# A change to a kernel

A Trainium2 kernel in Tile for eight cores. Each change is traced through the code before it is run; then its result is given, and at the end why.

## The inputs

From the reference program:

~~~python
kernel_name = 'mk_seq_preln_d1_jaxref_r4_123956'
~~~

The reference program's inputs, by name, type and shape, before any split over the cores:

~~~text
L0_attn_hidden_states: bfloat16 [2, 2048, 256]
L0_attn_Wq: bfloat16 [256, 256]
L0_attn_bq: bfloat16 [256]
L0_attn_Wqa: bfloat16 [256, 16]
L0_attn_bqa: bfloat16 [16]
L0_attn_Wk: bfloat16 [256, 256]
L0_attn_bk: bfloat16 [256]
L0_attn_Wka: bfloat16 [256, 16]
L0_attn_bka: bfloat16 [16]
L0_attn_Wt: bfloat16 [256, 256]
L0_attn_bt: bfloat16 [256]
L0_ffn_norm_weight: bfloat16 [256]
L0_ffn_router_w: bfloat16 [8, 256]
L0_ffn_sw1: bfloat16 [256, 1024]
L0_ffn_sb1: bfloat16 [1024]
L0_ffn_sw2: bfloat16 [1024, 256]
L0_ffn_sb2: bfloat16 [256]
L0_ffn_ew1: bfloat16 [8, 256, 1024]
L0_ffn_eb1: bfloat16 [8, 1024]
L0_ffn_ew2: bfloat16 [8, 1024, 256]
L0_ffn_eb2: bfloat16 [8, 256]
~~~

## The kernel

This version passes the check below. Parts that the changes do not touch are left out, as marked.

~~~python
from contextlib import ExitStack
from concourse import mybir
from concourse.replica_groups import get_cc_xor_peer_info
import concourse.bass as bass
bf = mybir.dt.bfloat16
f32 = mybir.dt.float32
i16 = mybir.dt.int16
i32 = mybir.dt.int32
u32 = mybir.dt.uint32
ALU = mybir.AluOpType
ACT = mybir.ActivationFunctionType
AX = mybir.AxisListType
ENG = mybir.EngineType
def input_shard_spec():
    return {"L0_attn_hidden_states": ("core_a", ("core_b", "hbm"), None)}
def kernel(tc, ins, outs):
    nc = tc.nc
    out = outs[0]
    G = [list(range(8))]
    V, S, P, T = nc.vector, nc.scalar, nc.gpsimd, nc.tensor
    pid = V.partition_id()
    b4 = V.snap((pid // 4) * 4, min_val=0, max_val=4)
    x_in = ins["L0_attn_hidden_states"]
    def after(late, early):
        tc.add_manual_dep(late.ins, early.ins.name,
                          mybir.DependencyInfo(mybir.DependencyClass.Sync, mybir.DependencyReason.DATA), reason="pace")
    with ExitStack() as es:
        cp = es.enter_context(tc.sbuf_pool(name="const", bufs=1))
        wp = es.enter_context(tc.sbuf_pool(name="wts", bufs=1))
        sp = es.enter_context(tc.sbuf_pool(name="work", bufs=1))
        rp = es.enter_context(tc.sbuf_pool(name="rot", bufs=2))
# ... lines 32 to 34 left out
        psm = es.enter_context(tc.psum_pool(name="psm", bufs=2))
        es.enter_context(tc.manual_schedule(engines={ENG.PE, ENG.SP, ENG.DVE, ENG.Activation, ENG.Pool}))
        def mm(shape, dt=f32):
            return pmm.tile(shape, dt, name="mm", tag="mm")
        def sm(shape, dt=f32):
            return psm.tile(shape, dt, name="sm", tag="sm")
        def wt(name, shape):
            return wp.tile(shape, bf, name=name)
        bj = cp.tile([128, 9], f32, name="bj")
        V.memset(bj[:], 0.0)
        V.tensor_copy(bj[:, 8:9], bj[:, bass.ds(b4, 1)])
        kd = "(k p) n -> p k n"
        xb = sp.tile([128, 4, 256], bf, name="xb")
        xsrc = x_in[0].rearrange("(p a) d -> p a d", a=4)
        Wq, Wk, Wt_ = wt("Wq", [128, 2, 256]), wt("Wk", [128, 2, 256]), wt("Wt", [128, 2, 256])
        Wqa, Wka = wt("Wqa", [128, 2, 16]), wt("Wka", [128, 2, 16])
        nc.sync.dma_start(out=xb[:, 0:2], in_=xsrc[:, 0:2])
# ... lines 52 to 54 left out
        nc.sync.dma_start(out=Wk[:], in_=ins["L0_attn_Wk"][:, :].rearrange(kd, p=128))
        vecs = wt("vecs", [128, 4, 2])
        nc.sync.dma_start(out=Wka[:], in_=ins["L0_attn_Wka"][:, :].rearrange(kd, p=128))
        for i, n in enumerate(("L0_attn_bq", "L0_attn_bk", "L0_ffn_norm_weight", "L0_attn_bt")):
            nc.sync.dma_start(out=vecs[:, i], in_=ins[n][:].rearrange("(k p) -> p k", p=128))
        nc.sync.dma_start(out=Wt_[:], in_=ins["L0_attn_Wt"][:, :].rearrange(kd, p=128))
        rw, rows, sb2r = wt("rw", [8, 256]), wt("rows", [2, 256]), wt("sb2r", [1, 256])
        nc.sync.dma_start(out=rw[:], in_=ins["L0_ffn_router_w"][:, :])
        for i, n in enumerate(("L0_attn_bq", "L0_attn_bt")):
            nc.sync.dma_start(out=rows[i:i + 1, :], in_=ins[n][:].unsqueeze(0))
        nc.sync.dma_start(out=sb2r[:], in_=ins["L0_ffn_sb2"][:].unsqueeze(0))
        sb1, eb1, eb2 = wt("sb1", [128, 8]), wt("eb1", [128, 8, 8]), wt("eb2", [8, 256])
        sw1, sw2 = wt("sw1", [128, 2, 1024]), wt("sw2", [128, 8, 256])
        w2r = "(p m) n -> p m n"
        early = wp.tile([128, 4, 2048], bf, name="ew_early", tag="ew_early")
        ew1 = [early[:, 2 * e].rearrange("p (k n) -> p k n", k=2) for e in range(2)]
        ew2 = [early[:, 2 * e + 1].rearrange("p (m n) -> p m n", m=8) for e in range(2)]
        ew1 += [wt(f"ew1_{e}", [128, 2, 1024])[:] for e in range(2, 8)]
        ew2 += [wt(f"ew2_{e}", [128, 8, 256])[:] for e in range(2, 8)]
        def load_big(t, src, gate):
            after(nc.sync.dma_start(out=t, in_=src), gate)
        def load_expert(e, which, gate):
            if which == 1:
                load_big(ew1[e], ins["L0_ffn_ew1"][e].rearrange(kd, p=128), gate)
            else:
                load_big(ew2[e], ins["L0_ffn_ew2"][e].rearrange(w2r, m=8), gate)
        onesb = cp.tile([128, 128], bf, name="onesb")
        P.memset(onesb[:], 1.0)
        identb = cp.tile([128, 128], bf, name="identb")
        P.affine_select(out=identb[:], in_=onesb[:], compare_op=ALU.is_equal, fill=0.0, base=0,
                        pattern=[[-1, 128]], channel_multiplier=1)
        cneg = cp.tile([128, 256], bf, name="cneg")
        P.memset(cneg[:], -1.0 / 256.0)
        Cm = cp.tile([128, 2, 256], bf, name="Cm")
        P.affine_select(out=Cm[:], in_=cneg[:].unsqueeze(1).to_broadcast([128, 2, 256]), compare_op=ALU.not_equal,
                        fill=255.0 / 256.0, base=0, pattern=[[128, 2], [-1, 256]], channel_multiplier=1)
        expo = cp.tile([128, 4], f32, name="expo")
        P.memset(expo[:], -0.5)
        onesf = cp.tile([128, 128], f32, name="onesf")
        P.memset(onesf[:], 1.0)
        warm = cp.tile([128, 1], f32, name="warm")
        S.activation(warm[:], onesb[:, 0:1], ACT.Exp)
        st = sp.tile([128, 4, 6], f32, name="st")
        mv = sp.tile([128, 4, 2], f32, name="mv")
        rs1 = sp.tile([128, 4], f32, name="rs1")
        xT = sp.tile([128, 2, 512], bf, name="xT")
        def tr_w(W):
            pt = mm([128, 2, 256], bf)
            for ki in range(2):
                for ko in range(2):
                    T.transpose(pt[:, ko, ki * 128:(ki + 1) * 128], W[:, ki, ko * 128:(ko + 1) * 128], identb[:])
            return pt
        def center(W, transposed):
            pt = mm([128, 2, 256])
            for j in range(2):
                for k in range(2):
                    if transposed:
                        T.matmul(pt[:, j], lhsT=W[:, k, j * 128:(j + 1) * 128], rhs=Cm[:, k], start=(k == 0), stop=(k == 1))
                    else:
                        T.matmul(pt[:, j], lhsT=Cm[:, k, j * 128:(j + 1) * 128], rhs=W[:, k], start=(k == 0), stop=(k == 1))
            return pt
        def wtile(name):
            return wp.tile([128, 2, 256], bf, name=name)
        def proj(Wc, a, pt):
            for k in range(2):
                T.matmul(pt[:], lhsT=xT[:, k, a * 128:(a + 1) * 128], rhs=Wc[:, k], start=(k == 0), stop=(k == 1))
        def stats(a):
            V.bn_stats(out=st[:, a], in_=xb[:, a])
            V.bn_aggr(out=mv[:, a], in_=st[:, a])
        def xT_half(h):
            pt = mm([128, 2, 256], bf)
            for a in range(2):
                for k in range(2):
                    T.transpose(pt[:, k, a * 128:(a + 1) * 128], xb[:, 2 * h + a, k * 128:(k + 1) * 128], identb[:])
            return pt
        def warm_pe(n):
            pt = mm([128, 128])
            for _ in range(n):
                T.matmul(pt[:], lhsT=onesb[:], rhs=onesb[:], start=True, stop=True)
# ... lines 134 to 140 left out
        ve1 = sp.tile([128, 4], f32, name="ve1")
        def bn(a):
            V.bn_stats(out=st[:, a], in_=xb[:, a])
        def ag(a):
            V.bn_aggr(out=mv[:, a], in_=st[:, a])
# ... lines 146 to 153 left out
        V.tensor_scalar(out=ve1[:], in0=mv[:, :, 1], scalar1=1e-5, scalar2=None, op0=ALU.add)
        P.tensor_tensor(out=rs1[:], in0=ve1[:], in1=expo[:], op=ALU.pow)
        V.tensor_copy(xT[:, :, 256:512], p1[:])
        hm0 = cp.tile([128, 2, 16], f32, name="hm0")
        hm = cp.tile([128, 2, 16], f32, name="hm")
        P.affine_select(out=hm0[:], in_=onesf[:, :32].rearrange("p (k h) -> p k h", k=2), compare_op=ALU.is_ge, fill=0.0, base=0,
                        pattern=[[128, 2], [-16, 16]], channel_multiplier=1)
        P.affine_select(out=hm[:], in_=hm0[:], compare_op=ALU.is_ge, fill=0.0, base=15,
                        pattern=[[-128, 2], [16, 16]], channel_multiplier=-1)
# ... lines 163 to 167 left out
        Wqq = sp.tile([128, 2, 16], bf, name="Wqq")
        V.tensor_scalar(out=Wqq[:], in0=pf[:], scalar1=0.25, scalar2=None, op0=ALU.mult)
        pWqc = center(Wq, False)
        Wqc = wtile("Wqc")
        S.copy(Wqc[:], pWqc[:])
        triu = cp.tile([128, 128], bf, name="triu")
        P.affine_select(out=triu[:], in_=onesb[:], compare_op=ALU.is_gt, fill=0.0, base=0,
                        pattern=[[1, 128]], channel_multiplier=-1)
        iot = cp.tile([128, 1024], i16, name="iot")
        P.iota(iot[:], pattern=[[1, 1024]], base=0, channel_multiplier=0)
        io8 = cp.tile([128, 8, 8], f32, name="io8")
        P.iota(io8[:], pattern=[[0, 8], [1, 8]], base=0, channel_multiplier=0, allow_small_or_imprecise_dtypes=True)
        def score_mm(LT, W):
            ps = sm([128, 4, 16])
            for a in range(4):
                for k in range(2):
                    T.matmul(ps[:, a], lhsT=LT[:, k, a * 128:(a + 1) * 128], rhs=W[:, k], start=(k == 0), stop=(k == 1))
            return ps
        def b4h(ap):
            return ap.unsqueeze(1).to_broadcast([128, 4, 16])
        def soft_max(ps, tag, fill1, fill2, fill3):
            sc = sp.tile([128, 4, 16], f32, name="sc" + tag)
            V.tensor_tensor(out=sc[:], in0=ps[:], in1=rs1[:].unsqueeze(2).to_broadcast([128, 4, 16]), op=ALU.mult)
            m16 = sp.tile([128, 16], bf, name="m16" + tag)
            V.tensor_reduce(out=m16[:], in_=sc[:].rearrange("p a h -> p h a"), axis=AX.X, op=ALU.max)
            pT = sm([16, 128], bf)
            T.transpose(pT[:], m16[:], identb[:])
            fill1()
            nm = sp.tile([16, 1], f32, name="nm" + tag)
            V.tensor_reduce(out=nm[:], in_=pT[:], axis=AX.X, op=ALU.max, negate=True)
            mb = sp.tile([16, 128], bf, name="mb" + tag)
            V.tensor_scalar(out=mb[:], in0=onesb[:16, :], scalar1=nm[:], scalar2=None, op0=ALU.mult)
            pa = sm([128, 2, 3, 16])
            T.matmul(pa[:, :, 2], lhsT=mb[:], rhs=identb[:16, :16].unsqueeze(1).to_broadcast([16, 2, 16]), start=True, stop=True)
            fill2()
            d = sp.tile([128, 4, 16], f32, name="d" + tag)
            V.tensor_tensor(out=d[:], in0=sc[:], in1=b4h(pa[:, 0, 2]), op=ALU.add)
            E = sp.tile([128, 4, 16], bf, name="E" + tag)
            S.activation(E[:], d[:], ACT.Exp)
            fill3()
            return E, pa
        def pool_send(E, pa, tok, tag):
# ... lines 210 to 214 left out
            t = sp.tile([128, 2, 3, 16], f32, name="t" + tag)
            V.tensor_tensor(out=t[:], in0=pa[:], in1=hm[:].unsqueeze(2).to_broadcast([128, 2, 3, 16]), op=ALU.mult)
            pay = sp.tile([128, 6], f32, name="pay" + tag)
            V.tensor_reduce(out=pay[:], in_=t[:].rearrange("p k j h -> p (k j) h"), axis=AX.X, op=ALU.add)
            al = sp.tile([128, 8, 6], f32, name="al" + tag)
            with tc.collective(replica_groups=G, shared_outs=[al[:]], sems=1) as cc:
                (recv,) = cc.sems
                inc = cc.remote_dma_broadcast_einops(al[:], pay[:], remote_sem=recv, repeat="R p f -> S p R f")
                cc.wait_inc(recv, inc, acquire=[al[:]])
            return al
        def combine(al, tag, scale=None):
            my = al[:, bass.ds(b4, 4), :].rearrange("p r (k j) -> p r k j", k=2)
            M = sp.tile([128, 2], f32, name="M" + tag)
            first = V.tensor_reduce(out=M[:], in_=my[:, :, :, 2].rearrange("p r k -> p k r"), axis=AX.X, op=ALU.min)
            F = sp.tile([128, 4, 2], f32, name="F" + tag)
            V.tensor_tensor(out=F[:], in0=M[:].unsqueeze(1).to_broadcast([128, 4, 2]), in1=my[:, :, :, 2], op=ALU.subtract)
            F2 = sp.tile([128, 4, 2], f32, name="F2" + tag)
            S.activation(F2[:], F[:], ACT.Exp)
            W = sp.tile([128, 4, 2, 2], f32, name="W" + tag)
            V.tensor_tensor(out=W[:], in0=my[:, :, :, 0:2], in1=F2[:].unsqueeze(3).to_broadcast([128, 4, 2, 2]), op=ALU.mult)
            R = sp.tile([128, 2, 2], f32, name="R" + tag)
            V.tensor_reduce(out=R[:], in_=W[:].rearrange("p r k j -> p k j r"), axis=AX.X, op=ALU.add)
            pr = sp.tile([128, 2], f32, name="pr" + tag)
            ri = sp.tile([128, 2], f32, name="ri" + tag)
            V.reciprocal(ri[:], R[:, :, 1])
            num = R[:, :, 0]
            if scale is not None:
                u = sp.tile([128, 2], f32, name="u" + tag)
                V.tensor_tensor(out=u[:], in0=num, in1=scale[:], op=ALU.mult)
                num = u[:]
            pr = sp.tile([128, 2], f32, name="pr" + tag)
            V.tensor_tensor(out=pr[:], in0=num, in1=ri[:], op=ALU.mult)
            return pr, first
        Qt = sp.tile([128, 4, 256], bf, name="Qt")
        Kt = sp.tile([128, 4, 256], bf, name="Kt")
        Wkc = wtile("Wkc")
        def evac_tok(eng, dst, a, pt):
            if eng is S:
                S.activation(dst[:, a], pt[:], ACT.Copy, scale=rs1[:, a:a + 1])
            else:
                V.tensor_scalar(out=dst[:, a], in0=pt[:], scalar1=rs1[:, a:a + 1], scalar2=None, op0=ALU.mult)
        ps = score_mm(xT, Wqq)
        pWkc = center(Wk, False)
        S.copy(Wkc[:], pWkc[:])
        def tok_tile(Wc, dst, a, eng):
            pt = mm([128, 256])
            proj(Wc, a, pt)
            return lambda: evac_tok(eng, dst, a, pt)
        late = []
        def fq1():
            tok_tile(Wqc, Qt, 0, S)()
        def fq2():
            late.append(tok_tile(Wqc, Qt, 1, S))
            late.append(tok_tile(Wqc, Qt, 2, V))
            late.append(tok_tile(Wqc, Qt, 3, S))
        def fq3():
            for f in late:
                f()
        Eq, paq = soft_max(ps, "q", fq1, fq2, fq3)
        alq = pool_send(Eq, paq, Qt, "q")
        vecf = cp.tile([128, 4, 2], f32, name="vecf")
        V.tensor_copy(vecf[:], vecs[:])
        Wka25 = sp.tile([128, 2, 16], f32, name="Wka25")
        V.tensor_scalar(out=Wka25[:], in0=Wka[:], scalar1=0.25, scalar2=None, op0=ALU.mult)
        Wkab = sp.tile([128, 2, 16], f32, name="Wkab")
        V.tensor_tensor(out=Wkab[:], in0=Wka25[:], in1=vecf[:, 0].unsqueeze(2).to_broadcast([128, 2, 16]), op=ALU.mult)
        kT = sp.tile([128, 2, 512], bf, name="kT")
# ... lines 282 to 287 left out
        after(nc.sync.dma_start(out=sb1[:], in_=ins["L0_ffn_sb1"][:].rearrange("(p m) -> p m", m=8)), g1)
        after(nc.sync.dma_start(out=eb2[:], in_=ins["L0_ffn_eb2"][:, :]), g1)
        load_big(sw1[:], ins["L0_ffn_sw1"][:, :].rearrange(kd, p=128), g1)
        load_big(sw2[:], ins["L0_ffn_sw2"][:, :].rearrange(w2r, m=8), g1)
        Wa = sp.tile([128, 2, 16], bf, name="Wa")
# ... lines 293 to 296 left out
        qT = sp.tile([128, 2, 512], bf, name="qT")
        def q_transposed(k):
            pt = mm([128, 512], bf)
            for a in range(4):
                T.transpose(pt[:, a * 128:(a + 1) * 128], Qt[:, a, k * 128:(k + 1) * 128], identb[:])
            S.activation(qT[:, k], pt[:], ACT.Identity, bias=vecf[:, 0, k:k + 1])
        q_transposed(0)
        ps = score_mm(kT, Wa)
        pq = sp.tile([128, 2], f32, name="pq")
        V.tensor_tensor(out=pq[:], in0=pr1[:], in1=vecf[:, 0], op=ALU.add)
        bkq = sp.tile([128, 2], f32, name="bkq")
        x1p = [pacc.tile([128, 2, 256], f32, name=f"x1p{h}") for h in range(2)]
        def x1(a):
            return x1p[a // 2][:, a % 2]
        def acc_mm(a, lhsT, rhs, start=False, stop=False):
            T.matmul(x1(a), lhsT=lhsT, rhs=rhs, start=start, stop=stop, skip_group_check=True)
        q_transposed(1)
        def fk1():
            for a in (0, 1):
                acc_mm(a, identb[:], xb[:, a], start=(a % 2 == 0))
        def fk2():
            for a in (2, 3):
                acc_mm(a, identb[:], xb[:, a], start=(a % 2 == 0))
            acc_mm(0, identb[:], Qt[:, 0])
        def fk3():
            V.tensor_tensor(out=bkq[:], in0=pq[:], in1=vecf[:, 1], op=ALU.mult)
        Ek, pak = soft_max(ps, "k", fk1, fk2, fk3)
        alk = pool_send(Ek, pak, Kt, "k")
        sb1f = cp.tile([128, 8], f32, name="sb1f")
        P.tensor_copy(sb1f[:], sb1[:])
        eoS = []
        for i in range(2):
            t = sp.tile([128, 2, 512], bf, name=f"eoS{i}")
# ... lines 330 to 337 left out
        Rf = sp.tile([128, 2, 8], f32, name="Rf")
        V.tensor_tensor(out=Rf[:], in0=prw[:], in1=vecf[:, 2].unsqueeze(2).to_broadcast([128, 2, 8]), op=ALU.mult)
        def split(dst, src):
            V.tensor_copy(dst[:, :, 0:8], src)
            V.tensor_tensor(out=dst[:, :, 8:16], in0=src, in1=dst[:, :, 0:8], op=ALU.subtract)
        RH = sp.tile([128, 2, 16], bf, name="RH")
        split(RH, Rf[:])
        for a in range(4):
            if a:
                acc_mm(a, identb[:], Qt[:, a])
            acc_mm(a, onesb[0:2, :], rows[:])
        p = tr_w(Wq)
        def hl_mm(dst, l0, l1, W):
            for i, (k, o) in enumerate(((0, 0), (1, 0), (0, 8), (1, 8))):
                T.matmul(dst, lhsT=(l0, l1)[k], rhs=W[:, k, o:o + 8], start=(i == 0), stop=(i == 3))
        pwr = sm([128, 2, 8])
        for j in range(2):
            hl_mm(pwr[:, j], WtT[:, 0, j * 128:(j + 1) * 128], WtT[:, 1, j * 128:(j + 1) * 128], RH)
        warm_pe(8)
        def s48(name):
            return sp.tile([128, 4, 8], f32, name=name)
        def s4(name):
            return sp.tile([128, 4], f32, name=name)
        def bc(ap):
            return ap.unsqueeze(2).to_broadcast([128, 4, 8])
        def be(ap):
            return ap.unsqueeze(1).to_broadcast([128, 4, 8])
        pr2, g2 = combine(alk, "k", pq)
        S.copy(WqT[:], p[:])
        load_expert(0, 1, g2)
        after(nc.sync.dma_start(out=eb1[:], in_=ins["L0_ffn_eb1"][:, :].rearrange("e (p m) -> p e m", m=8)), g2)
# ... lines 369 to 372 left out
        pk = sp.tile([128, 2], f32, name="pk")
        V.tensor_tensor(out=pk[:], in0=pr2[:], in1=bkq[:], op=ALU.add)
        Wts = sp.tile([128, 2, 256], bf, name="Wts")
        for k in range(2):
            V.tensor_scalar(out=Wts[:, k], in0=Wt_[:, k], scalar1=pk[:, k:k + 1], scalar2=None, op0=ALU.mult)
        WtR = sp.tile([128, 2, 8], f32, name="WtR")
        V.tensor_copy(WtR[:], pwr[:])
        bqb = sp.tile([128, 2, 128], bf, name="bqb")
        btb = sp.tile([128, 2, 128], bf, name="btb")
# ... lines 382 to 384 left out
        RHm = sp.tile([128, 2, 8], f32, name="RHm")
        for k in range(2):
            V.scalar_tensor_tensor(out=RHm[:, k], in0=WtR[:, k], scalar=pk[:, k:k + 1], in1=Rf[:, k], op0=ALU.mult, op1=ALU.add)
        RM = sp.tile([128, 2, 16], bf, name="RM")
        def x1_tile(a):
            for k in range(2):
                acc_mm(a, qT[:, k, a * 128:(a + 1) * 128], Wts[:, k], stop=(k == 1))
        for a in range(4):
            x1_tile(a)
        st2 = sp.tile([128, 4, 6], f32, name="st2")
        mv2 = sp.tile([128, 4, 2], f32, name="mv2")
        fr, nb2, ve2 = s4("fr"), s4("nb2"), s4("ve2")
        hh = sp.tile([128, 4, 256], bf, name="hh")
        nT = sp.tile([128, 2, 512], bf, name="nT")
        def bn2(a):
            V.bn_stats(out=st2[:, a], in_=x1(a))
        def ag2(a):
            V.bn_aggr(out=mv2[:, a], in_=st2[:, a])
        def pow2(h):
            hs = slice(2 * h, 2 * h + 2)
            V.tensor_scalar(out=ve2[:, hs], in0=mv2[:, hs, 1], scalar1=1.0 + 1e-8, scalar2=1e-13, op0=ALU.mult, op1=ALU.add)
            P.tensor_tensor(out=fr[:, hs], in0=ve2[:, hs], in1=expo[:, hs], op=ALU.pow)
        def ln2_apply(h):
            hs = slice(2 * h, 2 * h + 2)
            V.scalar_tensor_tensor(out=nb2[:, hs], in0=mv2[:, hs, 0], scalar=-1.0, in1=fr[:, hs], op0=ALU.mult, op1=ALU.mult)
            a = 2 * h
            V.tensor_scalar(out=hh[:, a], in0=x1(a), scalar1=mv2[:, a, 0:1], scalar2=fr[:, a:a + 1],
                            op0=ALU.subtract, op1=ALU.mult)
            a = 2 * h + 1
            S.activation(hh[:, a], x1(a), ACT.Identity, scale=fr[:, a:a + 1], bias=nb2[:, a:a + 1])
            pt = mm([128, 2, 256], bf)
            for a in range(2):
                for k in range(2):
                    T.transpose(pt[:, k, a * 128:(a + 1) * 128], hh[:, 2 * h + a, k * 128:(k + 1) * 128], identb[:])
            return pt
        def ln2_evac(h, pt):
            V.tensor_scalar(out=nT[:, 0, h * 256:(h + 1) * 256], in0=pt[:, 0], scalar1=vecf[:, 2, 0:1], scalar2=None, op0=ALU.mult)
            S.activation(nT[:, 1, h * 256:(h + 1) * 256], pt[:, 1], ACT.Copy, scale=vecf[:, 2, 1:2])
        bn2(0)
        bn2(1)
        ag2(0)
        ag2(1)
        bn2(2)
        pow2(0)
        bn2(3)
        ag2(2)
        ag2(3)
        split(RM, RHm[:])
        pow2(1)
        pb = sm([128, 6, 8])
        for a in range(4):
            sl = slice(a * 128, (a + 1) * 128)
            hl_mm(pb[:, a], xT[:, 0, sl], xT[:, 1, sl], RH)
        hl_mm(pb[:, 4], onesb[:], onesb[:], RH)
        hl_mm(pb[:, 5], btb[:, 0], btb[:, 1], RH)
        pg_ = sm([128, 3, 8])
        for j in range(2):
            hl_mm(pg_[:, j], WqT[:, 0, j * 128:(j + 1) * 128], WqT[:, 1, j * 128:(j + 1) * 128], RM)
        hl_mm(pg_[:, 2], bqb[:, 0], bqb[:, 1], RM)
        GM = sp.tile([128, 2, 16], bf, name="GM")
        csb = sp.tile([128, 2, 8], f32, name="csb")
        base = s48("base")
        pt0 = ln2_apply(0)
        split(GM, pg_[:, 0:2])
        pt1 = ln2_apply(1)
        ln2_evac(0, pt0)
        V.tensor_copy(csb[:], pb[:, 4:6])
        V.tensor_tensor(out=base[:], in0=pb[:, 0:4], in1=be(csb[:, 1]), op=ALU.add)
        V.tensor_tensor(out=base[:], in0=base[:], in1=be(pg_[:, 2]), op=ALU.add)
        pl = sm([128, 5, 8])
        hl_mm(pl[:, 4], onesb[:], onesb[:], GM)
        for a in range(4):
            sl = slice(a * 128, (a + 1) * 128)
            hl_mm(pl[:, a], xT[:, 0, sl], xT[:, 1, sl], GM)
        ln2_evac(1, pt1)
        lg, lgm, lm2, cg = s48("lg"), s48("lgm"), s48("lm2"), sp.tile([128, 8], f32, name="cg")
        V.tensor_copy(cg[:], pl[:, 4])
        V.tensor_tensor(out=lm2[:], in0=be(csb[:, 0]), in1=bc(mv2[:, :, 0]), op=ALU.mult)
        V.tensor_tensor(out=lgm[:], in0=be(cg[:]), in1=bc(mv[:, :, 0]), op=ALU.mult)
        V.tensor_tensor(out=lm2[:], in0=base[:], in1=lm2[:], op=ALU.subtract)
        V.tensor_tensor(out=lg[:], in0=pl[:, 0:4], in1=lgm[:], op=ALU.subtract)
        V.tensor_tensor(out=lg[:], in0=lg[:], in1=bc(rs1[:]), op=ALU.mult)
        V.tensor_tensor(out=lg[:], in0=lg[:], in1=lm2[:], op=ALU.add)
        V.tensor_tensor(out=lg[:], in0=lg[:], in1=bc(fr[:]), op=ALU.mult)
        gsh = sp.tile([128, 8, 512], bf, name="gsh")
        def shared1(m, eng):
            ph = mm([128, 512])
            for k in range(2):
                T.matmul(ph[:], lhsT=sw1[:, k, m::8], rhs=nT[:, k], start=(k == 0), stop=(k == 1))
            if eng is S:
                S.activation(gsh[:, m], ph[:], ACT.Relu, bias=sb1f[:, m:m + 1])
            else:
                V.tensor_scalar(out=gsh[:, m], in0=ph[:], scalar1=sb1f[:, m:m + 1], scalar2=0.0, op0=ALU.add, op1=ALU.max)
        def shared2(a):
            for m in range(8):
                acc_mm(a, gsh[:, m, a * 128:(a + 1) * 128], sw2[:, m])
            acc_mm(a, onesb[0:1, :], sb2r[:])
        shared1(0, S)
        ex, pr = s48("ex"), s48("pr")
        S.activation(ex[:], lg[:], ACT.Exp, scale=-1.0)
        V.tensor_scalar(out=ex[:], in0=ex[:], scalar1=1.0, scalar2=None, op0=ALU.add)
        V.reciprocal(pr[:], ex[:])
        mx8 = s48("mx8")
        ix8 = sp.tile([128, 4, 8], u32, name="ix8")
        for a in range(4):
            V.max(out=mx8[:, a], in_=pr[:, a])
        for a in range(4):
            V.max_index(out=ix8[:, a], in_max=mx8[:, a], in_values=pr[:, a])
        ixf = sp.tile([128, 4, 2], f32, name="ixf")
        V.tensor_copy(ixf[:], ix8[:, :, 0:2])
        oh = sp.tile([128, 4, 2, 8], f32, name="oh")
        V.tensor_tensor(out=oh[:], in0=io8[:].rearrange("p (a t) e -> p a t e", a=4),
                        in1=ixf[:].unsqueeze(3).to_broadcast([128, 4, 2, 8]), op=ALU.is_equal)
        mask = sp.tile([128, 4, 8], bf, name="mask")
        V.tensor_tensor(out=mask[:], in0=oh[:, :, 0], in1=oh[:, :, 1], op=ALU.add)
        for m in range(1, 8):
            shared1(m, S)
        pe2 = sm([128, 2, 8], bf)
        for k in range(2):
            T.transpose(pe2[:, k], eb2[:, k * 128:(k + 1) * 128], identb[:8, :8])
        eb2T = sp.tile([128, 2, 8], f32, name="eb2T")
        prk = sm([128, 5, 8])
        for a in range(4):
            T.matmul(prk[:, 4], lhsT=onesb[:], rhs=mask[:, a], start=(a == 0), stop=(a == 3))
# ... lines 509 to 512 left out
        V.tensor_scalar(out=mb_[:], in0=mask[:], scalar1=1024.0, scalar2=-1024.0, op0=ALU.mult, op1=ALU.add)
        ci = sp.tile([1, 8], i32, name="ci")
        V.tensor_scalar(out=ci[:], in0=prk[0:1, 4], scalar1=1.0, scalar2=512.0, op0=ALU.max, op1=ALU.min)
        V.tensor_tensor(out=rk[:], in0=prk[:, 0:4], in1=mb_[:], op=ALU.add)
        cnt = sp.tile([128, 8], f32, name="cnt")
# ... lines 518 to 521 left out
        eb1f = cp.tile([128, 8, 8], f32, name="eb1f")
        P.tensor_copy(eb1f[:], eb1[:])
        shared2(0)
        inc_ = sp.tile([128, 8], f32, name="inc_")
        V.tensor_tensor_scan(out=inc_[:], data0=onesf[:, :8], data1=cnt[:], initial=0.0, op0=ALU.mult, op1=ALU.add)
        off = sp.tile([128, 8], f32, name="off")
        V.tensor_tensor(out=off[:], in0=inc_[:], in1=cnt[:], op=ALU.subtract)
        oi = sp.tile([1, 8], i32, name="oi")
# ... lines 530 to 534 left out
        for nm, eng in (("T", T), ("S", S), ("V", V)):
            sh[nm] = [eng.shape_register(e) for e in range(8)]
            for q in range(2):
                eng.move_shape(sh[nm][4 * q:4 * q + 4], [[(1, n_e[e])] for e in range(4 * q, 4 * q + 4)])
        def dyn(nm, e, ap):
            return ap.shape_from_register(sh[nm][e])
        xga = {}
        Pes = {}
        def build(e):
            Pe = rp.tile([128, 4, 512], bf, name="Pe")
            for a in range(4):
                V.tensor_scalar(out=dyn("V", e, Pe[:, a]), in0=dyn("V", e, iot[:, 0:512]), scalar1=rk[:, a, e:e + 1], scalar2=None, op0=ALU.is_equal)
            Pes[e] = Pe
        def gather(e):
            xga[e] = r4.tile([128, 2, 512], bf, name="xga")
            for k in range(2):
                pg = mm([128, 512])
                for a in range(4):
                    T.matmul(dyn("T", e, pg[:]), lhsT=hh[:, a, k * 128:(k + 1) * 128], rhs=dyn("T", e, Pes[e][:, a]), start=(a == 0), stop=(a == 3))
                S.activation(dyn("S", e, xga[e][:, k]), dyn("S", e, pg[:]), ACT.Copy, scale=vecf[:, 2, k:k + 1])
        build(0)
        shared2(1)
        gather(0)
        build(1)
        shared2(2)
        gather(1)
        _, o_e = nc.values_load_multi_w_load_instructions(oi[0:1, :], engines=[ENG.DVE], min_val=0, max_val=1024,
                                                          skip_runtime_bounds_check_because=why)
        V.tensor_tensor(out=rank[:], in0=rank[:], in1=be(off[:]), op=ALU.add)
        pos, wgt = [], []
        den = s4("den")
        V.tensor_tensor(out=den[:], in0=mx8[:, :, 0], in1=mx8[:, :, 1], op=ALU.add)
        V.tensor_scalar(out=den[:], in0=den[:], scalar1=1e-6, scalar2=None, op0=ALU.add)
# ... lines 568 to 577 left out
        Pw = sp.tile([128, 4, 1024], bf, name="Pw")
        Sm = sp.tile([128, 8, 512], bf, name="Sm")
        def onehots(a):
            t1 = r4.tile([128, 1024], bf, name="t1")
            t2 = r4.tile([128, 1024], bf, name="t2")
            V.tensor_scalar(out=t1[:], in0=iot[:], scalar1=pos[0][:, a:a + 1], scalar2=wgt[0][:, a:a + 1], op0=ALU.is_equal, op1=ALU.mult)
            V.tensor_scalar(out=t2[:], in0=iot[:], scalar1=pos[1][:, a:a + 1], scalar2=wgt[1][:, a:a + 1], op0=ALU.is_equal, op1=ALU.mult)
            P.tensor_tensor(out=Pw[:, a], in0=t1[:], in1=t2[:], op=ALU.add)
        def sm_block(j, copy):
            pt = mm([128, 512], bf)
            for a in range(4):
                T.transpose(pt[:, a * 128:(a + 1) * 128], Pw[:, a, j * 128:(j + 1) * 128], identb[:])
            copy(Sm[:, j], pt[:])
        eoT = sp.tile([128, 2, 1536], bf, name="eoT")
        gs = {}
        def stage1(e):
            g = rp.tile([128, 8, 512], bf, name="g")
            for m in range(8):
                ph = mm([128, 512])
                for k in range(2):
                    T.matmul(dyn("T", e, ph[:]), lhsT=ew1[e][:, k, m::8], rhs=dyn("T", e, xga[e][:, k]), start=(k == 0), stop=(k == 1))
                if m % 2 == 0:
                    S.activation(dyn("S", e, g[:, m]), dyn("S", e, ph[:]), ACT.Relu, bias=eb1f[:, e, m:m + 1])
                else:
                    V.tensor_scalar(out=dyn("V", e, g[:, m]), in0=dyn("V", e, ph[:]), scalar1=eb1f[:, e, m:m + 1], scalar2=0.0, op0=ALU.add, op1=ALU.max)
            gs[e] = g
        def stage2(e):
            for k in range(2):
                po = sm([128, 512])
                for m in range(8):
                    T.matmul(dyn("T", e, po[:]), lhsT=ew2[e][:, m, k * 128:(k + 1) * 128], rhs=dyn("T", e, gs[e][:, m]), start=(m == 0), stop=(m == 7))
                S.activation(dyn("S", e, eoS[e % 2][:, k]), dyn("S", e, po[:]), ACT.Identity, bias=eb2T[:, k, e:e + 1])
        def pack(e):
            V.tensor_copy(eoT[:, :, bass.ds(o_e[e], 512)], eoS[e % 2][:])
        build(2)
        onehots(0)
        onehots(1)
        onehots(2)
        for e in range(8):
            stage1(e)
            if e == 0:
                onehots(3)
            if e >= 2:
                pack(e - 2)
            if e + 2 < 8:
                gather(e + 2)
            if e + 3 < 8:
                build(e + 3)
            if e:
                stage2(e - 1)
            if e == 3:
                ev = wp.tile([128, 4, 7, 256], bf, name="ev", tag="ew_early")
                P.memset(ev[:], 0.0)
            for j in {3: (0, 1), 4: (2, 3), 5: (4, 5), 6: (6, 7)}.get(e, ()):
                sm_block(j, V.tensor_copy)
        stage2(7)
        pack(6)
        pack(7)
        shared2(3)
        eo = sp.tile([128, 8, 256], bf, name="eo", tag="f4")
        for j in range(8):
            pt = mm([128, 256], bf)
            for k in range(2):
                T.transpose(pt[:, k * 128:(k + 1) * 128], eoT[:, k, j * 128:(j + 1) * 128], identb[:])
            (V.tensor_copy if j % 2 else S.copy)(eo[:, j], pt[:])
        of = out[:].flatten_outer_dims().rearrange("(r p a) d -> p r a d", r=8, p=128)
        order = (0, 2, 1, 3)
        obs = {}
        for a in order:
            for j in range(8):
                acc_mm(a, Sm[:, j, a * 128:(a + 1) * 128], eo[:, j], stop=(j == 7))
            ob = sp.tile([128, 256], bf, name=f"ob{a}")
            (V.tensor_copy if a % 2 else S.copy)(ob[:], x1(a))
            obs[a] = ob
        with tc.collective(replica_groups=G, shared_outs=[ev[:]], sems=4) as cc:
            for arm in tc.SwitchCoreId([ENG.Pool]):
                r = arm.logical % 8
                node, first = arm.node_id_4, arm.logical % 128 - r
                if r == 0:
                    cc.wait_entry_barrier(synchronizes=[ev[:]])
                    n = sum(get_cc_xor_peer_info(first + q, q, node_id_4=node).peer_dma_mask.bit_count() for q in range(1, 8))
                    for a in order:
                        cc.wait_inc(cc.sems[a], n, acquire=[ev[:, a]])
                else:
                    to = get_cc_xor_peer_info(first + r, r, node_id_4=node)
                    for a in order:
                        cc.remote_dma(ev[:, a, r - 1], obs[a][:], remote_sem=cc.sems[a], pid=to.peer_pid,
                                      routing_id=to.peer_routing_id, dma_engine_mask=to.peer_dma_mask)
        for a in order:
            nc.sync.dma_start(out=of[:, 0, a], in_=obs[a][:])
            nc.sync.dma_start(out=of[:, 1:8, a], in_=ev[:, a])
~~~

## The check

Each version is built for the chip and then run in the instruction-level simulator with its race detector on. The run must end, and the outputs must be finite and agree with the reference within bounds. A version can fail by a data race, a semaphore race, a deadlock, NaN or inf, wrong values, a read of memory that it has not written, or a refusal by the build. The simulator fills memory that was never written with NaN and refuses most reads of bytes that still belong to an earlier tile. Tile gives a tile its slot at its first write; tiles of one tag take their slots in the order in which the code first writes them, while other ready work may be reordered; a deadlock over slots is found when the kernel is built. The race detector takes semaphore waits and drains, with what follows from them, as order. Queue order serves between TensorE's matmuls and transposes, except in the row-tile case below; on another engine it does not order a compute instruction's write after an earlier compute instruction's read, whatever the distance. It also counts as data races, when nothing orders them, two engines on one PSUM bank and 32-partition quadrant, reads included; two matmuls from different row tiles of one tiling mode into one bank and quadrant; and two Pool instructions in which different Q7 cores both read or both write the same 16 partitions, the cores being counted from each operand's start partition. A wait on an engine's compute instruction covers its earlier compute instructions. Most reads of SBUF or PSUM bytes last written under another tensor's name are refused, padding included.

## Change 1, to the kernel above

~~~diff
--- before.py
+++ after.py
@@ -20,6 +20,7 @@
     V, S, P, T = nc.vector, nc.scalar, nc.gpsimd, nc.tensor
     pid = V.partition_id()
     b4 = V.snap((pid // 4) * 4, min_val=0, max_val=4)
+    b4s = S.snap((S.partition_id() // 4) * 4, min_val=0, max_val=4)
     x_in = ins["L0_attn_hidden_states"]
     def after(late, early):
         tc.add_manual_dep(late.ins, early.ins.name,
@@ -40,7 +41,7 @@
             return psm.tile(shape, dt, name="sm", tag="sm")
         def wt(name, shape):
             return wp.tile(shape, bf, name=name)
-        bj = cp.tile([128, 9], f32, name="bj")
+        bj = cp.tile([128, 10], f32, name="bj")
         V.memset(bj[:], 0.0)
         V.tensor_copy(bj[:, 8:9], bj[:, bass.ds(b4, 1)])
         kd = "(k p) n -> p k n"
@@ -58,11 +59,12 @@
         for i, n in enumerate(("L0_attn_bq", "L0_attn_bk", "L0_ffn_norm_weight", "L0_attn_bt")):
             nc.sync.dma_start(out=vecs[:, i], in_=ins[n][:].rearrange("(k p) -> p k", p=128))
         nc.sync.dma_start(out=Wt_[:], in_=ins["L0_attn_Wt"][:, :].rearrange(kd, p=128))
-        rw, rows, sb2r = wt("rw", [8, 256]), wt("rows", [2, 256]), wt("sb2r", [1, 256])
+        rw, rows = wt("rw", [8, 256]), wt("rows", [128, 2, 256])
+        P.memset(rows[:], 0.0)
         nc.sync.dma_start(out=rw[:], in_=ins["L0_ffn_router_w"][:, :])
         for i, n in enumerate(("L0_attn_bq", "L0_attn_bt")):
-            nc.sync.dma_start(out=rows[i:i + 1, :], in_=ins[n][:].unsqueeze(0))
-        nc.sync.dma_start(out=sb2r[:], in_=ins["L0_ffn_sb2"][:].unsqueeze(0))
+            nc.sync.dma_start(out=rows[i:i + 1, 0], in_=ins[n][:].unsqueeze(0))
+        nc.sync.dma_start(out=rows[0:1, 1], in_=ins["L0_ffn_sb2"][:].unsqueeze(0))
         sb1, eb1, eb2 = wt("sb1", [128, 8]), wt("eb1", [128, 8, 8]), wt("eb2", [8, 256])
         sw1, sw2 = wt("sw1", [128, 2, 1024]), wt("sw2", [128, 8, 256])
         w2r = "(p m) n -> p m n"
@@ -94,6 +96,7 @@
         P.memset(onesf[:], 1.0)
         warm = cp.tile([128, 1], f32, name="warm")
         S.activation(warm[:], onesb[:, 0:1], ACT.Exp)
+        S.copy(bj[:, 9:10], bj[:, bass.ds(b4s, 1)])
         st = sp.tile([128, 4, 6], f32, name="st")
         mv = sp.tile([128, 4, 2], f32, name="mv")
         rs1 = sp.tile([128, 4], f32, name="rs1")
@@ -193,12 +196,10 @@
             pT = sm([16, 128], bf)
             T.transpose(pT[:], m16[:], identb[:])
             fill1()
-            nm = sp.tile([16, 1], f32, name="nm" + tag)
+            nm = sp.tile([16, 1], bf, name="nm" + tag)
             V.tensor_reduce(out=nm[:], in_=pT[:], axis=AX.X, op=ALU.max, negate=True)
-            mb = sp.tile([16, 128], bf, name="mb" + tag)
-            V.tensor_scalar(out=mb[:], in0=onesb[:16, :], scalar1=nm[:], scalar2=None, op0=ALU.mult)
             pa = sm([128, 2, 3, 16])
-            T.matmul(pa[:, :, 2], lhsT=mb[:], rhs=identb[:16, :16].unsqueeze(1).to_broadcast([16, 2, 16]), start=True, stop=True)
+            T.matmul(pa[:, :, 2], lhsT=nm[:].to_broadcast([16, 128]), rhs=identb[:16, :16].unsqueeze(1).to_broadcast([16, 2, 16]), start=True, stop=True)
             fill2()
             d = sp.tile([128, 4, 16], f32, name="d" + tag)
             V.tensor_tensor(out=d[:], in0=sc[:], in1=b4h(pa[:, 0, 2]), op=ALU.add)
@@ -224,12 +225,12 @@
             return al
         def combine(al, tag, scale=None):
             my = al[:, bass.ds(b4, 4), :].rearrange("p r (k j) -> p r k j", k=2)
+            my_s = al[:, bass.ds(b4s, 4), :].rearrange("p r (k j) -> p r k j", k=2)
             M = sp.tile([128, 2], f32, name="M" + tag)
             first = V.tensor_reduce(out=M[:], in_=my[:, :, :, 2].rearrange("p r k -> p k r"), axis=AX.X, op=ALU.min)
-            F = sp.tile([128, 4, 2], f32, name="F" + tag)
-            V.tensor_tensor(out=F[:], in0=M[:].unsqueeze(1).to_broadcast([128, 4, 2]), in1=my[:, :, :, 2], op=ALU.subtract)
             F2 = sp.tile([128, 4, 2], f32, name="F2" + tag)
-            S.activation(F2[:], F[:], ACT.Exp)
+            for k in range(2):
+                S.activation(F2[:, :, k], my_s[:, :, k, 2], ACT.Exp, scale=-1.0, bias=M[:, k:k + 1])
             W = sp.tile([128, 4, 2, 2], f32, name="W" + tag)
             V.tensor_tensor(out=W[:], in0=my[:, :, :, 0:2], in1=F2[:].unsqueeze(3).to_broadcast([128, 4, 2, 2]), op=ALU.mult)
             R = sp.tile([128, 2, 2], f32, name="R" + tag)
@@ -263,8 +264,8 @@
         late = []
         def fq1():
             tok_tile(Wqc, Qt, 0, S)()
+            tok_tile(Wqc, Qt, 1, S)()
         def fq2():
-            late.append(tok_tile(Wqc, Qt, 1, S))
             late.append(tok_tile(Wqc, Qt, 2, V))
             late.append(tok_tile(Wqc, Qt, 3, S))
         def fq3():
@@ -301,22 +302,25 @@
                 T.transpose(pt[:, a * 128:(a + 1) * 128], Qt[:, a, k * 128:(k + 1) * 128], identb[:])
             S.activation(qT[:, k], pt[:], ACT.Identity, bias=vecf[:, 0, k:k + 1])
         q_transposed(0)
+        warm_pe(6)
         ps = score_mm(kT, Wa)
         pq = sp.tile([128, 2], f32, name="pq")
         V.tensor_tensor(out=pq[:], in0=pr1[:], in1=vecf[:, 0], op=ALU.add)
         bkq = sp.tile([128, 2], f32, name="bkq")
         x1p = [pacc.tile([128, 2, 256], f32, name=f"x1p{h}") for h in range(2)]
         def x1(a):
-            return x1p[a // 2][:, a % 2]
+            return x1p[a % 2][:, a // 2]
         def acc_mm(a, lhsT, rhs, start=False, stop=False):
             T.matmul(x1(a), lhsT=lhsT, rhs=rhs, start=start, stop=stop, skip_group_check=True)
         q_transposed(1)
+        warm_pe(4)
         def fk1():
             for a in (0, 1):
-                acc_mm(a, identb[:], xb[:, a], start=(a % 2 == 0))
+                acc_mm(a, identb[:], xb[:, a], start=(a < 2))
+            warm_pe(2)
         def fk2():
             for a in (2, 3):
-                acc_mm(a, identb[:], xb[:, a], start=(a % 2 == 0))
+                acc_mm(a, identb[:], xb[:, a], start=(a < 2))
             acc_mm(0, identb[:], Qt[:, 0])
         def fk3():
             V.tensor_tensor(out=bkq[:], in0=pq[:], in1=vecf[:, 1], op=ALU.mult)
@@ -345,7 +349,7 @@
         for a in range(4):
             if a:
                 acc_mm(a, identb[:], Qt[:, a])
-            acc_mm(a, onesb[0:2, :], rows[:])
+            acc_mm(a, onesb[:], rows[:, 0])
         p = tr_w(Wq)
         def hl_mm(dst, l0, l1, W):
             for i, (k, o) in enumerate(((0, 0), (1, 0), (0, 8), (1, 8))):
@@ -353,7 +357,6 @@
         pwr = sm([128, 2, 8])
         for j in range(2):
             hl_mm(pwr[:, j], WtT[:, 0, j * 128:(j + 1) * 128], WtT[:, 1, j * 128:(j + 1) * 128], RH)
-        warm_pe(8)
         def s48(name):
             return sp.tile([128, 4, 8], f32, name=name)
         def s4(name):
@@ -389,54 +392,33 @@
         def x1_tile(a):
             for k in range(2):
                 acc_mm(a, qT[:, k, a * 128:(a + 1) * 128], Wts[:, k], stop=(k == 1))
-        for a in range(4):
+        for a in (0, 2, 1, 3):
             x1_tile(a)
         st2 = sp.tile([128, 4, 6], f32, name="st2")
         mv2 = sp.tile([128, 4, 2], f32, name="mv2")
         fr, nb2, ve2 = s4("fr"), s4("nb2"), s4("ve2")
-        hh = sp.tile([128, 4, 256], bf, name="hh")
-        nT = sp.tile([128, 2, 512], bf, name="nT")
+        hh = [sp.tile([128, 256], bf, name=f"hh{a}") for a in range(4)]
+        nT = [sp.tile([128, 512], bf, name=f"nT{k}") for k in range(2)]
         def bn2(a):
             V.bn_stats(out=st2[:, a], in_=x1(a))
         def ag2(a):
             V.bn_aggr(out=mv2[:, a], in_=st2[:, a])
-        def pow2(h):
-            hs = slice(2 * h, 2 * h + 2)
-            V.tensor_scalar(out=ve2[:, hs], in0=mv2[:, hs, 1], scalar1=1.0 + 1e-8, scalar2=1e-13, op0=ALU.mult, op1=ALU.add)
-            P.tensor_tensor(out=fr[:, hs], in0=ve2[:, hs], in1=expo[:, hs], op=ALU.pow)
-        def ln2_apply(h):
-            hs = slice(2 * h, 2 * h + 2)
-            V.scalar_tensor_tensor(out=nb2[:, hs], in0=mv2[:, hs, 0], scalar=-1.0, in1=fr[:, hs], op0=ALU.mult, op1=ALU.mult)
-            a = 2 * h
-            V.tensor_scalar(out=hh[:, a], in0=x1(a), scalar1=mv2[:, a, 0:1], scalar2=fr[:, a:a + 1],
-                            op0=ALU.subtract, op1=ALU.mult)
-            a = 2 * h + 1
-            S.activation(hh[:, a], x1(a), ACT.Identity, scale=fr[:, a:a + 1], bias=nb2[:, a:a + 1])
-            pt = mm([128, 2, 256], bf)
-            for a in range(2):
-                for k in range(2):
-                    T.transpose(pt[:, k, a * 128:(a + 1) * 128], hh[:, 2 * h + a, k * 128:(k + 1) * 128], identb[:])
-            return pt
-        def ln2_evac(h, pt):
-            V.tensor_scalar(out=nT[:, 0, h * 256:(h + 1) * 256], in0=pt[:, 0], scalar1=vecf[:, 2, 0:1], scalar2=None, op0=ALU.mult)
-            S.activation(nT[:, 1, h * 256:(h + 1) * 256], pt[:, 1], ACT.Copy, scale=vecf[:, 2, 1:2])
-        bn2(0)
-        bn2(1)
+        for a in (0, 2, 1):
+            bn2(a)
         ag2(0)
-        ag2(1)
-        bn2(2)
-        pow2(0)
         bn2(3)
-        ag2(2)
-        ag2(3)
+        for a in (2, 1, 3):
+            ag2(a)
+        V.tensor_scalar(out=ve2[:], in0=mv2[:, :, 1], scalar1=1.0 + 1e-8, scalar2=1e-13, op0=ALU.mult, op1=ALU.add)
+        P.tensor_tensor(out=fr[:], in0=ve2[:], in1=expo[:], op=ALU.pow)
         split(RM, RHm[:])
-        pow2(1)
         pb = sm([128, 6, 8])
         for a in range(4):
             sl = slice(a * 128, (a + 1) * 128)
             hl_mm(pb[:, a], xT[:, 0, sl], xT[:, 1, sl], RH)
         hl_mm(pb[:, 4], onesb[:], onesb[:], RH)
         hl_mm(pb[:, 5], btb[:, 0], btb[:, 1], RH)
+        warm_pe(12)
         pg_ = sm([128, 3, 8])
         for j in range(2):
             hl_mm(pg_[:, j], WqT[:, 0, j * 128:(j + 1) * 128], WqT[:, 1, j * 128:(j + 1) * 128], RM)
@@ -444,22 +426,38 @@
         GM = sp.tile([128, 2, 16], bf, name="GM")
         csb = sp.tile([128, 2, 8], f32, name="csb")
         base = s48("base")
-        pt0 = ln2_apply(0)
+        warm_pe(8)
         split(GM, pg_[:, 0:2])
-        pt1 = ln2_apply(1)
-        ln2_evac(0, pt0)
         V.tensor_copy(csb[:], pb[:, 4:6])
         V.tensor_tensor(out=base[:], in0=pb[:, 0:4], in1=be(csb[:, 1]), op=ALU.add)
+        lm2 = s48("lm2")
+        V.tensor_tensor(out=lm2[:], in0=be(csb[:, 0]), in1=bc(mv2[:, :, 0]), op=ALU.mult)
         V.tensor_tensor(out=base[:], in0=base[:], in1=be(pg_[:, 2]), op=ALU.add)
+        V.scalar_tensor_tensor(out=nb2[:], in0=mv2[:, :, 0], scalar=-1.0, in1=fr[:], op0=ALU.mult, op1=ALU.mult)
+        for a in (0, 2, 1, 3):
+            if a % 2 == 0:
+                V.tensor_scalar(out=hh[a][:], in0=x1(a), scalar1=mv2[:, a, 0:1], scalar2=fr[:, a:a + 1],
+                                op0=ALU.subtract, op1=ALU.mult)
+            else:
+                S.activation(hh[a][:], x1(a), ACT.Identity, scale=fr[:, a:a + 1], bias=nb2[:, a:a + 1])
         pl = sm([128, 5, 8])
         hl_mm(pl[:, 4], onesb[:], onesb[:], GM)
         for a in range(4):
             sl = slice(a * 128, (a + 1) * 128)
             hl_mm(pl[:, a], xT[:, 0, sl], xT[:, 1, sl], GM)
-        ln2_evac(1, pt1)
-        lg, lgm, lm2, cg = s48("lg"), s48("lgm"), s48("lm2"), sp.tile([128, 8], f32, name="cg")
+        for h in range(2):
+            pts = []
+            for k in range(2):
+                pt = mm([128, 256], bf)
+                for a in range(2):
+                    T.transpose(pt[:, a * 128:(a + 1) * 128], hh[2 * h + a][:, k * 128:(k + 1) * 128], identb[:])
+                pts.append(pt)
+            V.tensor_scalar(out=nT[0][:, h * 256:(h + 1) * 256], in0=pts[0][:], scalar1=vecf[:, 2, 0:1], scalar2=None, op0=ALU.mult)
+            S.activation(nT[1][:, h * 256:(h + 1) * 256], pts[1][:], ACT.Copy, scale=vecf[:, 2, 1:2])
+            if h == 0:
+                warm_pe(6)
+        lg, lgm, cg = s48("lg"), s48("lgm"), sp.tile([128, 8], f32, name="cg")
         V.tensor_copy(cg[:], pl[:, 4])
-        V.tensor_tensor(out=lm2[:], in0=be(csb[:, 0]), in1=bc(mv2[:, :, 0]), op=ALU.mult)
         V.tensor_tensor(out=lgm[:], in0=be(cg[:]), in1=bc(mv[:, :, 0]), op=ALU.mult)
         V.tensor_tensor(out=lm2[:], in0=base[:], in1=lm2[:], op=ALU.subtract)
         V.tensor_tensor(out=lg[:], in0=pl[:, 0:4], in1=lgm[:], op=ALU.subtract)
@@ -470,7 +468,7 @@
         def shared1(m, eng):
             ph = mm([128, 512])
             for k in range(2):
-                T.matmul(ph[:], lhsT=sw1[:, k, m::8], rhs=nT[:, k], start=(k == 0), stop=(k == 1))
+                T.matmul(ph[:], lhsT=sw1[:, k, m::8], rhs=nT[k][:], start=(k == 0), stop=(k == 1))
             if eng is S:
                 S.activation(gsh[:, m], ph[:], ACT.Relu, bias=sb1f[:, m:m + 1])
             else:
@@ -478,10 +476,13 @@
         def shared2(a):
             for m in range(8):
                 acc_mm(a, gsh[:, m, a * 128:(a + 1) * 128], sw2[:, m])
-            acc_mm(a, onesb[0:1, :], sb2r[:])
+            acc_mm(a, onesb[:], rows[:, 1])
         shared1(0, S)
+        shared1(1, S)
         ex, pr = s48("ex"), s48("pr")
         S.activation(ex[:], lg[:], ACT.Exp, scale=-1.0)
+        shared1(2, V)
+        shared1(3, S)
         V.tensor_scalar(out=ex[:], in0=ex[:], scalar1=1.0, scalar2=None, op0=ALU.add)
         V.reciprocal(pr[:], ex[:])
         mx8 = s48("mx8")
@@ -497,8 +498,8 @@
                         in1=ixf[:].unsqueeze(3).to_broadcast([128, 4, 2, 8]), op=ALU.is_equal)
         mask = sp.tile([128, 4, 8], bf, name="mask")
         V.tensor_tensor(out=mask[:], in0=oh[:, :, 0], in1=oh[:, :, 1], op=ALU.add)
-        for m in range(1, 8):
-            shared1(m, S)
+        for m in range(4, 8):
+            shared1(m, V if m == 5 else S)
         pe2 = sm([128, 2, 8], bf)
         for k in range(2):
             T.transpose(pe2[:, k], eb2[:, k * 128:(k + 1) * 128], identb[:8, :8])
@@ -550,7 +551,7 @@
             for k in range(2):
                 pg = mm([128, 512])
                 for a in range(4):
-                    T.matmul(dyn("T", e, pg[:]), lhsT=hh[:, a, k * 128:(k + 1) * 128], rhs=dyn("T", e, Pes[e][:, a]), start=(a == 0), stop=(a == 3))
+                    T.matmul(dyn("T", e, pg[:]), lhsT=hh[a][:, k * 128:(k + 1) * 128], rhs=dyn("T", e, Pes[e][:, a]), start=(a == 0), stop=(a == 3))
                 S.activation(dyn("S", e, xga[e][:, k]), dyn("S", e, pg[:]), ACT.Copy, scale=vecf[:, 2, k:k + 1])
         build(0)
         shared2(1)
@@ -590,48 +591,50 @@
             copy(Sm[:, j], pt[:])
         eoT = sp.tile([128, 2, 1536], bf, name="eoT")
         gs = {}
-        def stage1(e):
-            g = rp.tile([128, 8, 512], bf, name="g")
-            for m in range(8):
-                ph = mm([128, 512])
-                for k in range(2):
-                    T.matmul(dyn("T", e, ph[:]), lhsT=ew1[e][:, k, m::8], rhs=dyn("T", e, xga[e][:, k]), start=(k == 0), stop=(k == 1))
-                if m % 2 == 0:
-                    S.activation(dyn("S", e, g[:, m]), dyn("S", e, ph[:]), ACT.Relu, bias=eb1f[:, e, m:m + 1])
-                else:
-                    V.tensor_scalar(out=dyn("V", e, g[:, m]), in0=dyn("V", e, ph[:]), scalar1=eb1f[:, e, m:m + 1], scalar2=0.0, op0=ALU.add, op1=ALU.max)
-            gs[e] = g
-        def stage2(e):
-            for k in range(2):
-                po = sm([128, 512])
-                for m in range(8):
-                    T.matmul(dyn("T", e, po[:]), lhsT=ew2[e][:, m, k * 128:(k + 1) * 128], rhs=dyn("T", e, gs[e][:, m]), start=(m == 0), stop=(m == 7))
-                S.activation(dyn("S", e, eoS[e % 2][:, k]), dyn("S", e, po[:]), ACT.Identity, bias=eb2T[:, k, e:e + 1])
+        def up(e, m):
+            if m == 0:
+                gs[e] = rp.tile([128, 8, 512], bf, name="g")
+            ph = mm([128, 512])
+            for k in range(2):
+                T.matmul(dyn("T", e, ph[:]), lhsT=ew1[e][:, k, m::8], rhs=dyn("T", e, xga[e][:, k]), start=(k == 0), stop=(k == 1))
+            if m % 2 == 0:
+                S.activation(dyn("S", e, gs[e][:, m]), dyn("S", e, ph[:]), ACT.Relu, bias=eb1f[:, e, m:m + 1])
+            else:
+                V.tensor_scalar(out=dyn("V", e, gs[e][:, m]), in0=dyn("V", e, ph[:]), scalar1=eb1f[:, e, m:m + 1], scalar2=0.0, op0=ALU.add, op1=ALU.max)
+        po = {}
+        def down(e, m):
+            if m == 0:
+                po[e] = [sm([128, 512]) for k in range(2)]
+            for k in range(2):
+                T.matmul(dyn("T", e, po[e][k][:]), lhsT=ew2[e][:, m, k * 128:(k + 1) * 128], rhs=dyn("T", e, gs[e][:, m]), start=(m == 0), stop=(m == 7))
+        def down_out(e):
+            for k in range(2):
+                S.activation(dyn("S", e, eoS[e % 2][:, k]), dyn("S", e, po[e][k][:]), ACT.Identity, bias=eb2T[:, k, e:e + 1])
         def pack(e):
             V.tensor_copy(eoT[:, :, bass.ds(o_e[e], 512)], eoS[e % 2][:])
         build(2)
         onehots(0)
-        onehots(1)
-        onehots(2)
         for e in range(8):
-            stage1(e)
-            if e == 0:
-                onehots(3)
-            if e >= 2:
-                pack(e - 2)
             if e + 2 < 8:
                 gather(e + 2)
-            if e + 3 < 8:
-                build(e + 3)
+            for m in range(8):
+                up(e, m)
+                if e:
+                    down(e - 1, m)
+                if m == 1 and e >= 2:
+                    pack(e - 2)
+                if m == 3 and e + 3 < 8:
+                    build(e + 3)
             if e:
-                stage2(e - 1)
-            if e == 3:
-                ev = wp.tile([128, 4, 7, 256], bf, name="ev", tag="ew_early")
-                P.memset(ev[:], 0.0)
-            for j in {3: (0, 1), 4: (2, 3), 5: (4, 5), 6: (6, 7)}.get(e, ()):
+                down_out(e - 1)
+            if e < 3:
+                onehots(e + 1)
+            for j in {4: (0, 1), 5: (2, 3), 6: (4, 5), 7: (6, 7)}.get(e, ()):
                 sm_block(j, V.tensor_copy)
-        stage2(7)
         pack(6)
+        for m in range(8):
+            down(7, m)
+        down_out(7)
         pack(7)
         shared2(3)
         eo = sp.tile([128, 8, 256], bf, name="eo", tag="f4")
@@ -649,20 +652,20 @@
             ob = sp.tile([128, 256], bf, name=f"ob{a}")
             (V.tensor_copy if a % 2 else S.copy)(ob[:], x1(a))
             obs[a] = ob
+        ev = wp.tile([128, 4, 7, 256], bf, name="ev", tag="ew_early")
         with tc.collective(replica_groups=G, shared_outs=[ev[:]], sems=4) as cc:
-            for arm in tc.SwitchCoreId([ENG.Pool]):
+            for arm in tc.SwitchCoreId([ENG.Pool, ENG.SP]):
                 r = arm.logical % 8
                 node, first = arm.node_id_4, arm.logical % 128 - r
                 if r == 0:
+                    n = sum(get_cc_xor_peer_info(first + q, q, node_id_4=node).peer_dma_mask.bit_count() for q in range(1, 8))
                     cc.wait_entry_barrier(synchronizes=[ev[:]])
-                    n = sum(get_cc_xor_peer_info(first + q, q, node_id_4=node).peer_dma_mask.bit_count() for q in range(1, 8))
                     for a in order:
+                        nc.sync.dma_start(out=of[:, 0, a], in_=obs[a][:])
                         cc.wait_inc(cc.sems[a], n, acquire=[ev[:, a]])
+                        nc.sync.dma_start(out=of[:, 1:8, a], in_=ev[:, a])
                 else:
                     to = get_cc_xor_peer_info(first + r, r, node_id_4=node)
                     for a in order:
                         cc.remote_dma(ev[:, a, r - 1], obs[a][:], remote_sem=cc.sems[a], pid=to.peer_pid,
                                       routing_id=to.peer_routing_id, dma_engine_mask=to.peer_dma_mask)
-        for a in order:
-            nc.sync.dma_start(out=of[:, 0, a], in_=obs[a][:])
-            nc.sync.dma_start(out=of[:, 1:8, a], in_=ev[:, a])
~~~

### Trace

1. Hunks in order.
   - `b4s`: a second snapped register, on ScalarE, range 0 to 4.
   - `bj` grows to 10 columns. `S.copy` reads `bj` at `b4s` and writes column 9.
   - `rows` becomes [128, 2, 256] with a Pool memset. `sb2r` moves into `rows[0:1, 1]`.
   - `soft_max`: `nm` is bf16 and is broadcast as the stationary operand. `mb` goes.
   - `combine`: `F` goes. Two activations read `my_s`.
   - `fq1`/`fq2`: Qt tile 1 is evacuated earlier.
   - `warm_pe` calls are added and one is removed.
   - `x1` maps `a` to bank `a % 2`, half `a // 2`, with `start=(a < 2)`.
   - `hh` and `nT` are split into separate tiles, and the second norm is reordered.
   - `shared1` uses VectorE for m = 2 and 5.
   - The expert loop interleaves `up` and `down`. `gather` leads the trip.
   - `ev` loses its memset and is created at the end. Output DMAs move into arm r = 0, with SP in the switch.

2. `bj`. Who writes what the ScalarE copy reads? `V.memset(bj[:], 0.0)` covers all ten columns under that name. The read is column 0 or 4, the write column 9. Tile puts the wait across the engines. Closed.

3. `rows`. Is any stale byte contracted? `P.memset(rows[:], 0.0)` writes 128 × 512 elements first. The DMAs then put bq at [0, 0], bt at [1, 0] and sb2 at [0, 1]. The ones matmul over `rows[:, 0]` gives bq + bt + 126 zeros, and `rows[:, 1]` gives sb2. The memset needs nothing from the SP queue, so its wait there cannot close a cycle. The tile is 1024 bytes against the former 512 + 512.

4. `nm[:].to_broadcast([16, 128])` as `lhsT`. Is a step-0 weight read legal? The Trainium skill gives fast weight load a column step range from -1,023 to 1,024, which holds 0. Values: `pT` holds bf16, so its negated maximum is exact in bf16, and the former `mb` was the same number times 1.0. Max is not an accumulation, and `m16` already takes a bf16 max. K = 16, M = 128, output `pa[:, :, 2]`, as it was.

5. `combine`. Formerly F = M - my, then exp. Now exp(-1.0·my + M[:, k]), the same quantity. `my_s[:, :, k, 2]` is [128, 4], and `F2[:, :, k]` is [128, 4] with step 2. k = 0 and 1 fill all of `F2` before `W` reads it. `b4s` reaches 4 + 4 = 8, the size of `al`. M comes from VectorE and is a tracked bias operand. Part of `pool_send` is left out, but the printed part still ends with `cc.wait_inc(recv, inc, acquire=[al[:]])`. That write to `al` is what the ScalarE read must follow.

6. `x1` banks: 0 and 2 in x1p0, 1 and 3 in x1p1. Does a start flag wipe a live partial sum? In `fk1`, a = 0 starts bank 0 and a = 1 starts bank 1. In `fk2`, a = 2 and 3 come without start, find their columns' bits clear and overwrite. Every later matmul adds. The skill's idiom is exactly this: `first_mm` only on the first matmul in that bank and quadrant, with disjoint columns.

7. Bank conflicts on these. `bn2` runs on VectorE alone. For `hh`, VectorE reads a = 0, 2 (bank 0) and ScalarE reads 1, 3 (bank 1), so the two engines no longer share a bank. At the end, the matmuls for a = 2 enter bank 0 after `S.copy` of x1(0). Same tensor and bank, so Tile serialises them.

8. Second norm. Operands: `ve2` needs all four `ag2`, which precede it. `fr` comes from Pool, and `nb2` and `hh` follow. `lm2` uses `csb` after its copy and `mv2` after `ag2`. `sm` slots: `pb`, `pg_`, then `pl` in `pb`'s slot. The readers of `pb` are the `csb` copy and the first `base` add, both written before `pl` and independent of it. No cycle. Each `pt` is [128, 256], filled by two 128-column transposes, and h = 0, 1 fill both halves of `nT[0]` and `nT[1]`. The warm tiles have no reader, so they release on PE's own progress.

9. `shared1` for m = 0..3: ScalarE does relu 0, relu 1, exp, relu 3, and VectorE does relu 2 before the add to `ex`. The exp needs `lg`, already ahead on VectorE. VectorE's relu 2 needs nothing that waits for the exp. All eight `gsh` columns are written.

10. Expert loop, e = 0: `gather(2)` reads Pe 2, built before the loop. `up(0, 0..7)`; `build(3)` at m = 3 takes the slot of Pe 1, whose gather is behind. `onehots(1)`.
    e = 3: `gather(5)` reads Pe 5, built at e = 2. `up(3)` with `down(2)`; `pack(1)` at m = 1 reads what `down_out(1)` wrote at the end of e = 2. `down_out(2)` then overwrites `eoS[0]`, last read by `pack(0)` at e = 2.
    e = 7: `up(7)` with `down(6)`, `pack(5)`, `down_out(6)`. Afterwards `pack(6)`, `down(7)`, `down_out(7)`, `pack(7)`. Packs stay ascending.

11. Does `gather(e + 2)` ahead of `up(e)` run out of `xga` slots? Experts e, e+1, e+2 are live, so three are needed. The pool line of `r4` is left out. It is a different pool from `rp`, which has `bufs=2`, and its name says four. The printed lines show no shortage, but this stays a residual risk.

12. `g` has two slots: `gs[e]` replaces `gs[e - 2]`, whose `down` ended in trip e - 1. `po` takes both `sm` slots from `down(e - 1, 0)` to `down_out(e - 1)`, with no other `sm` user in between. The two accumulation groups lie in two tiles, hence two banks. `sm_block` at e = 4..7 covers j = 0..7 after `onehots(3)` at e = 2.

13. `ev` without its memset, in the slot of `early`. Who writes it before core 0 reads it? For each a, peers r = 1..7 write `ev[:, a, r - 1]`, so all seven blocks. `cc.wait_inc(cc.sems[a], n, acquire=[ev[:, a]])` precedes the DMA out of `ev[:, a]`. Can a peer write before core 0 has finished reading `early`? Its last reads are `down(1)` at e = 2. `shared_outs=[ev[:]]` hands the bytes to the collective, and `cc.wait_entry_barrier(synchronizes=[ev[:]])` remains. `al` is likewise a shared out with no earlier local write.

14. Other cores: the memset let them read `ev` as bytes written under its own name, but that read has gone too. They no longer write `out`. Formerly they wrote only their own block and zeros, which could not agree with a full reference, so a comparison there could not have passed. SP in arm 0 reads `obs[a]`, written by ScalarE or VectorE before the switch. Its wait on Pool's acquire is Tile's to place.

15. Weighing: no certain fault was met. The riskiest new access is the SP read of `ev[:, a]` in the recycled slot, closed by the `wait_inc` with its acquire. The `xga` slot count and the switch over two engines leave some doubt, a build-time deadlock being the likeliest alternative. The forecast is a pass.

Verdict before the run: it passes the check (chance of passing: 77 in 100).

### Result

The version passed the check.

## Why change 1 passed

A near version deadlocked:

~~~text
concourse.bass_interp.DeadlockException: Deadlock detected!
Tile sm_670 (needed by I-671, InstMatmult from kernel.py::356) is waiting for a slot of tag 'sm' (without tag= or offset=, a tile's tag is its name) of pool 'psm' (bufs=2); all of that tag's slots are held by sm_597, sm_635.
If the tiles on a line above must be live at the same time, raise bufs= for their tag or give some of them another tag.
Core 0, ins I-672, InstMatmult from kernel.py::356 deadlocked waiting for instruction I-671, InstMatmult from kernel.py::356 to start in instruction I-672
[cut]
~~~

From that version to this one:

~~~diff
--- before.py
+++ after.py
@@ -430,6 +430,8 @@
         split(GM, pg_[:, 0:2])
         V.tensor_copy(csb[:], pb[:, 4:6])
+        V.tensor_tensor(out=base[:], in0=pb[:, 0:4], in1=be(csb[:, 1]), op=ALU.add)
         lm2 = s48("lm2")
         V.tensor_tensor(out=lm2[:], in0=be(csb[:, 0]), in1=bc(mv2[:, :, 0]), op=ALU.mult)
+        V.tensor_tensor(out=base[:], in0=base[:], in1=be(pg_[:, 2]), op=ALU.add)
         V.scalar_tensor_tensor(out=nb2[:], in0=mv2[:, :, 0], scalar=-1.0, in1=fr[:], op0=ALU.mult, op1=ALU.mult)
         for a in (0, 2, 1, 3):
@@ -455,6 +457,4 @@
             if h == 0:
                 warm_pe(6)
-        V.tensor_tensor(out=base[:], in0=pb[:, 0:4], in1=be(csb[:, 1]), op=ALU.add)
-        V.tensor_tensor(out=base[:], in0=base[:], in1=be(pg_[:, 2]), op=ALU.add)
         lg, lgm, cg = s48("lg"), s48("lgm"), sp.tile([128, 8], f32, name="cg")
         V.tensor_copy(cg[:], pl[:, 4])
~~~

The fragile place is the third `sm` tile of the second norm. `psm` has `bufs=2`, and `pb`, `pg_` and `pl` are created in that order, so `pl` needs a slot that one of the first two has released. In the passing version both `base` adds, the last readers of `pb[:, 0:4]` and `pg_[:, 2]`, stand before `pl = sm([128, 5, 8])` and wait for nothing behind it.

The near version wrote the adds after the loop that evacuates `nT`. VectorE, listed in `manual_schedule`, then reaches them only after `V.tensor_scalar(out=nT[0]...`. That evacuation needs the `hh` transposes, which TensorE issues after the `pl` matmuls. Those matmuls wait for a slot that the adds still hold, so the cycle closes.

The message fits: `sm_670` waits while `sm_597` and `sm_635` hold both slots. They are likely `pl`, `pb` and `pg_`, as the message gives no kernel names. I-671 would be the first `pl` matmul and I-672 the one queued behind it.

The deciding rule comes from the message and the code: a tag's slot is reused only when an earlier tile has had its last use, and under `manual_schedule` each listed engine keeps its written order.

On a chip. No chip run of this version is shown, and a pass in the simulator leaves that open.

The trace in hindsight. The forecast was right. Step 8 decided it: it named `pl` in `pb`'s slot and found both readers of `pb` "written before `pl` and independent of it". It did not state that TensorE and VectorE keep written order, and it left out `pg_`'s last reader, the second `base` add.

Step 14 is false in "Its wait on Pool's acquire": `cc.wait_inc` by default executes nothing on Pool; the SP DMA that reads `ev[:, a]` itself waits for the count `n`.

Step 11 rested on the left-out `r4` line and a guess from its name; step 14's claim about comparison on other cores is also a guess. The pass settles, for the build and simulator, the `xga` slot doubt and the two-engine switch.

To carry over. When instructions are reordered under a manual schedule, check for each new tile of a full tag that the last readers of at least one of the tiles holding its slots stand, on their own engine, before anything that needs work queued behind the new tile's first write.
